# Layer-normalised two-window attention, routed expert layers and a convolution block

A Trainium2 kernel in raw Bass, and a series of changes to it. Each change is traced through the code, then its result is given.

The kernel gives each of the five engines its own instruction stream and orders them with named semaphores. The sync engine loads `x_sb`, weights and constants and fills three rotating `q_stack`/`k_stack` buffers, while GPSIMD clears buffers, raises variances to the power -0.5 and issues the indirect gathers and scatters of the expert layers. The tensor engine projects, computes scores into PSUM banks 0 and 1 for the row maxima and into `st_ps` for the exponentials, and later runs the experts and the convolution. The vector engine takes statistics, maxima and routing decisions and adds results into `x_sb`; the scalar engine computes `Exp` and copies PSUM into SBUF. A bank or buffer is reused behind a semaphore wait that follows its last read.

## The inputs

The reference program's inputs, by name, type and shape:

~~~text
x: float32 [8, 128, 256]
ctx_2048: float32 [8, 128, 256]
L0_xattn_Wq: float32 [512, 256]
L0_xattn_Wk: float32 [256, 64]
L0_xattn_Wv: float32 [256, 64]
L0_xattn_Wsk: float32 [256, 64]
L0_xattn_Wsv: float32 [256, 64]
L0_xattn_Wo: float32 [256, 256]
L0_ffn_router_w: float32 [256, 16]
L0_ffn_W1: float32 [16, 256, 512]
L0_ffn_W2: float32 [16, 512, 256]
L1_xattn_ssm_kernel: float32 [16, 256]
L1_xattn_D: float32 [16]
L1_ffn_gate_w: float32 [256, 8]
L1_ffn_w_gate: float32 [8, 256, 176]
L1_ffn_w_up: float32 [8, 256, 176]
L1_ffn_w_down: float32 [8, 176, 256]
L1_ffn_sw_gate: float32 [256, 352]
L1_ffn_sw_up: float32 [256, 352]
L1_ffn_sw_down: float32 [352, 256]
~~~

## The kernel

This version passes the check below. Parts that the changes do not touch are left out, as marked.

~~~python
from contextlib import ExitStack
import numpy as np
import concourse.bass as bass
from concourse import mybir
F32 = mybir.dt.float32
BF16 = mybir.dt.bfloat16
I32 = mybir.dt.int32
U32 = mybir.dt.uint32
ALU = mybir.AluOpType
ACT = mybir.ActivationFunctionType
AX = mybir.AxisListType
P = 128
B = 8
D = 256
KD = D // P
T = B * P
H0 = 32
G0 = 8
HG = H0 // G0
HD = 8
SLOPE, NS, NQ = 48, 96, 99
WIN_SSM, WIN_ATT = 64, 32
SCALE = 1.0 / float(np.sqrt(HD))
NEG = -1e30
VC = 32
HC = 16
CW = 8
LC = 2 * P
TB = 4
EPS = 1e-5
BUFS = 3
LATE = 9
HALF = T // 2
MOE = [
    dict(E=16, W=512, rows=[128, 128, 128, 128]),
    dict(E=8, W=352, rows=[128, 48]),
]
for _m in MOE:
    _m["tiles"] = 2 * T // P + _m["E"] - 1
NT = MOE[0]["tiles"]
RAMP = P + 1 + 2 * B + NT
def build(nc, a, out, upto=99, dbg=None):
    with ExitStack() as ctx:
        def sb(name, shape, dt=F32):
            return ctx.enter_context(nc.sbuf_tensor(name, shape, dt))
        def sem(name):
            return ctx.enter_context(nc.semaphore(name))
        bank = [ctx.enter_context(nc.psum_tensor(f"bank{i}", [P, 512], F32)) for i in range(4)]
        st_ps = [ctx.enter_context(nc.psum_tensor(f"st_ps{i}", [P, 2, 512], F32)) for i in range(2)]
        banks = [bank[0], bank[1], bank[2], bank[3], st_ps[0][:, 0, :], st_ps[0][:, 1, :],
                 st_ps[1][:, 0, :], st_ps[1][:, 1, :]]
        def bk(i):
            return banks[i][:, :] if i < 4 else banks[i]
        qd = nc.dram_tensor("q_parts_by_row", [3, HD, H0, T], BF16, kind="Internal").ap()
        kd = nc.dram_tensor("k_parts_by_row", [6, HD, G0, 2, T], BF16, kind="Internal").ap()
        hd = nc.dram_tensor("rows", [T, D], F32, kind="Internal").ap()
        yd = nc.dram_tensor("results", [2 * T + NT * P, D], F32, kind="Internal").ap()
        kc = nc.dram_tensor("kernels_with_d", [HC, P - 1 + LC], F32, kind="Internal").ap()
        wall = sb("wall", [P, 16 * 2048])
        x_sb = sb("x_sb", [P, B, D])
        h_sb = sb("h_sb", [P, B, D])
        hT = sb("hT", [P, KD, T])
# ... lines 63 to 70 left out
        wk = wall[:, at_w + 1024:at_w + 1536].rearrange("p (c n) -> p c n", c=4)
        wv = wall[:, at_w + 1536:at_w + 1792].rearrange("p (c n) -> p c n", c=4)
        wo = sb("wo", [P, KD, D])
        masks = sb("masks", [P, 3, 512], BF16)
        identf = sb("identf", [P, P])
        identb = sb("identb", [P, P], BF16)
        tri = sb("tri", [P, P], BF16)
        onesb = sb("onesb", [P, P], BF16)
        ramp = sb("ramp", [P, RAMP])
# ... lines 80 to 110 left out
        def carve(n):
            at[0] += n
            assert at[0] <= 4608, at[0]
            return parts[:, at[0] - n: at[0]]
# ... lines 115 to 163 left out
        d_col = wall[0:HC, at_c + 384:at_c + 385]
        names = ("x_in const_in ctx_in proj_in late_in wo_in stack_zero h_out neg_set stats_done var_done rstd_done "
                 "h_done tr_done tr_copied qk_proj qk_copied qk_split v_proj v_copied half_copied half_turned "
                 "s_done s_reduced mT_done mneg_done m_split st_done exp_done pv_done v_ready norm_done "
                 "oT_done oT_copied wo_done x_added const_rows dve_chain pool_chain act_chain "
                 "lay1_in ctxl_in kv_done conv_done conv_used kpad_in kpad_done kpad_out convT_done back_done back_added "
                 "out_done sh_up sh_sil sh_act sh_tr sh_trc sh_dn sh_dn_used").split()
        S = {n: sem(n) for n in names}
        stack_in = [sem(f"stack_in_{p}") for p in range(BUFS)]
        parts_out = [sem(f"parts_out_{h}") for h in range(2)]
        m_in = [sem(f"m_in_{p}") for p in range(BUFS)]
        expert_in = sem("expert_in")
        toep_in = [sem(f"toep_in_{p}") for p in range(TB)]
        M = []
        for L in range(2):
            mn = ("logit_done logit_copied top_done prob_exp hot_done rank_done cnt_done places_done rows_done slot_done rows_in "
                  "xT_done xT_copied w1_done sil_done act_done hT_done hT_copied w2_done y_done combined").split()
            m = {n: sem(f"moe{L}_{n}") for n in mn}
            m["xin"] = [sem(f"moe{L}_xin{p}") for p in range(2)]
            m["stored"] = [sem(f"moe{L}_stored{p}") for p in range(2)]
            m["gathered"] = [sem(f"moe{L}_gathered{k}") for k in range(2)]
            M.append(m)
        block = ctx.enter_context(nc.Block())
        class Chain:
            def __init__(self, eng, s):
                self.eng, self.s, self.n, self.dyn = eng, s, 0, 0
            def link(self, ins):
                self.n += 1
                ins.then_inc(self.s, 1)
                self.eng.wait_ge(self.s, self.dyn + self.n)
        def stack_load(sp, b, p, wait=True):
            if wait:
                sp.wait_ge(S["s_done"], 16 * b - 15)
            ts = slice(P * b, P * b + P) if isinstance(b, int) else bass.ds(b * P, P)
            sp.dma_start(k_stack[p][0:6 * HD].rearrange("p g s t -> p (g s) t"),
                         kd[:, :, :, :, ts].rearrange("r d g s t -> (r d) (g s) t")).then_inc(stack_in[p], 16)
            for r0, n in ((0, 3), (24, 2), (40, 1)):
                sp.dma_start(q_stack[p][r0:r0 + HD * n, :].rearrange("p (h t) -> p h t", h=H0),
                             qd[0:n, :, :, ts].rearrange("j d h t -> (j d) h t")).then_inc(stack_in[p], 16)
        STACKED = 16 * 4
        def rows_out(sp, n):
            for b in range(0, B, 2):
                sp.wait_ge(S["h_done"], n * B + b + 2)
                sp.dma_start(hd[P * b:P * (b + 2), :].rearrange("(b p) d -> p b d", p=P), h_sb[:, b:b + 2, :]
                             ).then_inc(S["h_out"], 16)
        def results_in(sp, L):
            m, n = M[L], MOE[L]["tiles"]
            sp.wait_ge(m["stored"][0], 16 * ((n + 1) // 2))
            sp.wait_ge(m["stored"][1], 16 * (n // 2))
            for b in range(0, B, 4):
                for k in range(2):
                    sp.dma_start(y_in[k][:, b:b + 4, :],
                                 yd[T * k + P * b:T * k + P * (b + 4), :].rearrange("(b p) d -> p b d", p=P)
                                 ).then_inc(m["gathered"][b // 4], 16)
        @block.sync
        def _(sp):
            for b in range(B):
                sp.dma_start(x_sb[:, b, :], a["x"][b]).then_inc(S["x_in"], 16)
            sp.dma_start(identf[:, :], a["identf"]).then_inc(S["const_in"], 16)
            sp.dma_start(cT[:, :, :], a["ctx_d"]).then_inc(S["ctx_in"], 16)
            sp.dma_start(wq, a["wq"]).then_inc(S["proj_in"], 16)
            sp.dma_start(wk, a["wk"]).then_inc(S["proj_in"], 16)
            sp.dma_start(wv, a["wv"]).then_inc(S["proj_in"], 16)
            sp.dma_start(wo[:, :, :], a["wo"]).then_inc(S["late_in"], 16)
            sp.dma_start(masks[:, :, :], a["masks"]).then_inc(S["late_in"], 16)
            sp.dma_start(identb[:, :], a["identb"]).then_inc(S["late_in"], 16)
            sp.dma_start(router[:, :, :], a["router"]).then_inc(S["late_in"], 16)
            sp.dma_start(router1[:, :, :], a["gate_w"]).then_inc(S["late_in"], 16)
            sp.wait_ge(S["stack_zero"], 2)
            for p in range(BUFS):
                sp.dma_start(q_stack[p][SLOPE:SLOPE + 3, :], a["slope_rows"]).then_inc(S["const_rows"], 16)
                sp.dma_start(k_stack[p][SLOPE:SLOPE + 3], a["key_rows"][0:3]).then_inc(S["const_rows"], 16)
# ... lines 236 to 258 left out
            def experts(e, n):
                es = slice(e, e + n) if isinstance(e, int) else bass.ds(e, n)
                sp.dma_start(moe_w[0][:, es, :], a["w_moe0"][:, es, :]).then_inc(expert_in, 16)
            experts(0, 3)
            with sp.Fori(0, 2) as i:
                stack_load(sp, 2 + BUFS * i, 2)
                stack_load(sp, 3 + BUFS * i, 0)
                experts(3 * i + 3, 3)
                stack_load(sp, 4 + BUFS * i, 1)
            if upto < 1:
                return
            sp.wait_ge(S["pv_done"], 2 * B)
            experts(9, 3)
            if upto < 2:
                return
            rows_out(sp, 1)
            experts(12, 4)
            sp.wait_ge(S["x_added"], B)
            sp.dma_start(ctx_l, a["ctx_l"]).then_inc(S["ctxl_in"], 16)
            if upto < 3:
                return
            sp.wait_ge(M[0]["w2_done"], MOE[0]["tiles"])
            results_in(sp, 0)
            def toep_load(h, p, first=False):
                if not first:
                    sp.wait_ge(S["conv_done"], 2 * h - 6)
                src = bass.AP(tensor=kc.tensor, offset=h * (P - 1 + LC), ap=[[1, P], [1, LC]])
                sp.dma_start(toep[p], src).then_inc(toep_in[p], 16)
            for h in range(TB):
                toep_load(h, h, True)
            sp.dma_start(moe_w[1], a["w_moe1"]).then_inc(S["lay1_in"], 16)
            sp.dma_start(sgu, a["sgu"]).then_inc(S["lay1_in"], 16)
            sp.dma_start(sdn, a["sdn"]).then_inc(S["lay1_in"], 16)
            with sp.Fori(1, HC // TB) as i:
                for k in range(TB):
                    toep_load(TB * i + k, k)
            if upto < 4:
                return
            rows_out(sp, 3)
            results_in(sp, 1)
            for b in range(B):
                sp.wait_ge(M[1]["combined"], 2 * (b - b % 2) + 3 + b % 2)
                sp.dma_start(out[b], x_sb[:, b, :]).then_inc(S["out_done"], 16)
            sp.wait_ge(S["out_done"], 16 * B)
        NORM_PARTS = [(0, 0, B), (1, 0, B - 1), (1, B - 1, B), (2, 0, B // 2), (2, B // 2, B),
                      (3, 0, B // 2), (3, B // 2, B)]
        def pow_rstd(pool, n):
            for i, (norm, lo, hi) in enumerate(NORM_PARTS):
                if norm == n:
                    pool.wait_ge(S["var_done"], i + 1)
                    pool.tensor_tensor(rstd[:, lo:hi], vare[:, lo:hi], neghalf[:, lo:hi], ALU.pow
                                       ).then_inc(S["rstd_done"], 1)
        def moe_pool(pool, L):
            m, n = M[L], MOE[L]["tiles"]
            pool.wait_ge(S["h_out"], 16 * 4 * (L + 1))
            pool.wait_ge(m["slot_done"], 1)
            def gather(t):
                to, ready = (xt[t % 2], m["xin"][t % 2]) if L == 0 else (x_tiles[:, t, :], m["rows_in"])
                if L == 0 and t >= 2:
                    pool.wait_ge(m["xT_done"], t - 1)
                pool.indirect_dma_start(to, None, hd[:, :], bass.IndirectOffsetOnAxis(src_row[:, t:t + 1], 0)
                                        ).then_inc(ready, 16)
            def scatter(t):
                p = t % 2
                pool.wait_ge(m["y_done"], t + 1)
                pool.indirect_dma_start(yd[:, :], bass.IndirectOffsetOnAxis(dst_row[:, t:t + 1], 0), y_sb[p], None
                                        ).then_inc(m["stored"][p], 16)
            if L == 0:
                for t in range(3):
                    gather(t)
                for t in range(n):
                    if t + 3 < n:
                        gather(t + 3)
                    scatter(t)
            else:
                for t in range(n):
                    gather(t)
                for t in range(n):
                    scatter(t)
        @block.gpsimd
        def _(pool):
            pool.memset(neghalf[:, :], -0.5).then_inc(S["neg_set"], 1)
            pool.memset(onesb[:, :], 1.0).then_inc(S["neg_set"], 1)
            pool.memset(v_buf[:, :, :, :, HD + 1:VC], 0.0).then_inc(S["neg_set"], 1)
            pool.memset(v_buf[:, :, :, :, HD:HD + 1], 1.0).then_inc(S["neg_set"], 1)
            pool.memset(wall[:, att:at_k], 0.0).then_inc(S["stack_zero"], 1)
            pool.memset(wall[:, at_k:at_p], 0.0).then_inc(S["stack_zero"], 1)
            pool.dma_start(tri[:, :], a["tri"]).then_inc(S["wo_in"], 16)
            pool.dma_start(ramp[:, :], a["ramp"]).then_inc(S["wo_in"], 16)
            pool.wait_ge(S["neg_set"], 1)
            pow_rstd(pool, 0)
            pool.wait_ge(S["neg_set"], 4)
            def v_copy(b, p, first=False):
                if not first:
                    pool.wait_ge(S["pv_done"], 2 * b - 3)
                src = v_all[:, b] if isinstance(b, int) else v_all[:, bass.ds(b, 1)].rearrange("p o s g d -> p (o s) g d")
                pool.tensor_copy(v_buf[:, p, :, :, 0:HD], src).then_inc(S["v_ready"], 1)
            pool.wait_ge(S["v_copied"], 2 * B)
            v_copy(0, 0, True)
            v_copy(1, 1, True)
            with pool.Fori(0, 2) as i:
                for o in (2, 3, 4):
                    v_copy(o + BUFS * i, o % BUFS)
            if upto < 2:
                return
            pow_rstd(pool, 1)
            moe_pool(pool, 0)
            if upto < 3:
                return
            pool.wait_ge(S["ctxl_in"], 16)
            pool.wait_ge(M[0]["w2_done"], MOE[0]["tiles"])
            def products(h, p, first=False):
                if not first:
                    pool.wait_ge(S["conv_done"], 2 * (h - 1))
                cols = slice(CW * h, CW * h + CW) if isinstance(h, int) else bass.ds(h * CW, CW)
                for c in range(2):
                    k = ctx_l[:, c, :, cols]
                    pool.tensor_tensor(kv[p][:, c, :].rearrange("p (b i j) -> p b i j", b=B, i=CW),
                                       k.unsqueeze(3).to_broadcast([P, B, CW, CW]),
                                       k.unsqueeze(2).to_broadcast([P, B, CW, CW]),
                                       ALU.mult).then_inc(S["kv_done"], 1)
            products(0, 0, True)
            products(1, 1, True)
            pow_rstd(pool, 2)
            with pool.Fori(1, HC // 2) as i:
                products(2 * i, 0)
                products(2 * i + 1, 1)
            if upto < 4:
                return
            pow_rstd(pool, 3)
            moe_pool(pool, 1)
        UNITS = [4, 4, 4, 4, 0, 0, 0, 0]
        UNITS_FIRST = [10, 2, 2, 2, 0, 0, 0, 0]
        class Norm:
            def __init__(self, dve):
                self.dve, self.n_stats, self.n_var, self.n_h = dve, 0, 0, 0
            def statistics(self, b):
                self.dve.bn_stats(stats[:, b, :], x_sb[:, b, :]).then_inc(S["stats_done"], 1)
                self.n_stats += 1
            def variance(self):
                lo, hi = NORM_PARTS[self.n_var][1:]
                self.dve.wait_ge(S["stats_done"], self.n_stats)
                for b in range(lo, hi):
                    self.dve.bn_aggr(mv[:, b, :], stats[:, b, :]).then_inc(S["stats_done"], 1)
                self.n_stats += hi - lo
                self.dve.wait_ge(S["stats_done"], self.n_stats)
                self.dve.tensor_scalar(vare[:, lo:hi], mv[:, lo:hi, 1], EPS, None, ALU.add
                                       ).then_inc(S["var_done"], 1)
                self.n_var += 1
            def rescale(self):
                lo, hi = NORM_PARTS[self.n_h][1:]
                self.n_h += 1
                self.dve.wait_ge(S["rstd_done"], self.n_h)
                for b in range(lo, hi):
                    self.dve.tensor_scalar(h_sb[:, b, :], x_sb[:, b, :], mv[:, b, 0:1], rstd[:, b:b + 1],
                                           ALU.subtract, ALU.mult).then_inc(S["h_done"], 1)
        def add_and_norm(norm, add):
            for lo in (0, B // 2):
                add(lo, lo + B // 2)
                for b in range(lo, lo + B // 2):
                    norm.statistics(b)
                norm.variance()
                if lo:
                    norm.rescale()
            norm.rescale()
        def moe_vector(dve, chain, L):
            m, E, n = M[L], MOE[L]["E"], MOE[L]["tiles"]
            lg, ho, hb, ba = logits[:, :, 0:E], hot[:, :, :, 0:E], hotb[:, :, 0:E], base[:, :, 0:E]
            def over_e(ap):
                return ap.unsqueeze(2).to_broadcast([P, B, E])
            dve.wait_ge(S["wo_in"], 32)
            dve.wait_ge(m["logit_done"], B)
            src = bk(0)[:, 0:B * E].rearrange("p (b e) -> p b e", b=B)
# ... lines 432 to 441 left out
            for b in range(B):
                dve.max(top[:, b, :], logits[:, b, 0:E]).then_inc(m["top_done"], 1)
            dve.wait_ge(m["top_done"], B)
            for b in range(B):
# ... lines 446 to 453 left out
            for k in range(2):
                chain.link(dve.tensor_copy(idxf[:, k, :], topi[:, :, k]))
                chain.link(dve.tensor_tensor(ho[:, k], iota[:, 0:E].unsqueeze(1).to_broadcast([P, B, E]),
                                             over_e(idxf[:, k, :]), ALU.is_equal))
            dve.tensor_tensor(hb, ho[:, 0], ho[:, 1], ALU.add).then_inc(m["hot_done"], 1)
            if L == 0:
                dve.wait_ge(m["prob_exp"], 1)
# ... lines 461 to 517 left out
            chain.link(dve.scalar_tensor_tensor(by[5], by[2], -float(P), by[4], ALU.add, ALU.add))
            dve.tensor_scalar(src_row[:, 0:n], by[5], 0.0, None, ALU.max).then_inc(m["slot_done"], 1)
            if L == 1:
                shared_vector(dve)
# ... lines 522 to 531 left out
            def gate(t, j, p, first=False):
                dve.wait_ge(m["sil_done"], t + 1)
                if not first:
                    dve.wait_ge(m["hT_done"], t - 1)
                dve.tensor_tensor(act_h[p][:, 0:176], gs[p], bk(p)[:, 176:352], ALU.mult
                                  ).then_inc(m["act_done"], 1)
            def step(t, j, p, first=False, last=False):
                hT_copy(t, j, p, first)
                if L == 1 and not last:
                    gate(t + 1, j, 1 - p, first and p == 0)
# ... lines 542 to 549 left out
        def combine(dve, chain, L, lo, hi):
            m = M[L]
            for k in range(2):
                for b in range(lo, hi):
                    dve.wait_ge(m["gathered"][b // 4], 32)
                    if k == 1:
                        dve.wait_ge(m["combined"], lo + b + 1)
                    dve.scalar_tensor_tensor(x_sb[:, b, :], y_in[k][:, b, :], pw[:, k, b:b + 1],
                                             x_sb[:, b, :], ALU.mult, ALU.add).then_inc(m["combined"], 1)
            dve.wait_ge(m["combined"], 2 * hi)
        def shared_vector(dve):
# ... lines 561 to 568 left out
                    shared_add(dve, b - 1)
            shared_add(dve, B - 1)
        def shared_add(dve, b):
            dve.wait_ge(S["sh_dn"], b + 1)
            dve.tensor_tensor(x_sb[:, b, :], x_sb[:, b, :], bk(0)[:, 256:512], ALU.add
                              ).then_inc(S["sh_dn_used"], 1)
        @block.vector
        def _(dve):
            chain = Chain(dve, S["dve_chain"])
            dve.wait_ge(S["x_in"], 16 * B)
            norm = Norm(dve)
            for b in range(B):
                norm.statistics(b)
            norm.variance()
            norm.rescale()
            for u in range(6):
                hf, m = divmod(u, 3)
                ts = slice(HALF * hf, HALF * (hf + 1))
                part = [q_parts[:, j, m, ts] if m < 2 else k_parts[:, j, ts] for j in range(3)]
# ... lines 588 to 593 left out
                dve.wait_ge(S["v_proj"], u + 1)
                for b in range(4 * u, 4 * u + 4):
                    for s in range(2):
                        dve.tensor_copy(v_all[:, b, s, :, :],
                                        bk(6 + u)[:, P * (b % 4) + 64 * s: P * (b % 4) + 64 * s + 64]
                                        .rearrange("p (g d) -> p g d", g=G0)).then_inc(S["v_copied"], 1)
            dve.wait_ge(S["kpad_in"], 32)
            dve.tensor_tensor(kpad[:, P - 1:P], kpad[:, P - 1:P], d_col, ALU.add).then_inc(S["kpad_done"], 1)
            def reduce(b, p, u):
                dve.wait_ge(S["late_in"], 80)
                dve.wait_ge(S["s_done"], 16 * b + u + 1)
                for h in (2 * u, 2 * u + 1):
                    s = bk(u % 2)[:, 256 * (h % 2):256 * (h % 2) + 256]
                    ins = dve.tensor_tensor_reduce(s, s, masks[:, 0, 0:256], 1.0, -3e38, ALU.add, ALU.max,
                                                   mx[:, p, h:h + 1])
                ins.then_inc(S["s_reduced"], 1)
            def split_max(b, p):
                dve.wait_ge(S["mT_done"], b + 1)
                ins = dve.tensor_scalar(mneg[:, :], bk(3)[0:H0, 0:P], -1.0, None, ALU.mult)
                ins.then_inc(S["mneg_done"], 1)
                dve.wait_ge(S["mneg_done"], b + 1)
                chain.link(dve.tensor_copy(msplit[:, p, 0, :], mneg[:, :]))
                chain.link(dve.tensor_tensor(mres[:, :], mneg[:, :], msplit[:, p, 0, :], ALU.subtract))
                chain.link(dve.tensor_copy(msplit[:, p, 1, :], mres[:, :]))
                dve.tensor_tensor(msplit[:, p, 2, :], mres[:, :], msplit[:, p, 1, :],
                                  ALU.subtract).then_inc(S["m_split"], 1)
# ... lines 620 to 629 left out
            def add_attention(b):
                dve.wait_ge(S["wo_done"], b + 1)
                xb = x_sb[:, b, :] if isinstance(b, int) else x_sb[:, bass.ds(b, 1), :].rearrange("p o d -> p (o d)")
                dve.tensor_tensor(xb, xb, bk(3)[:, 256:512], ALU.add).then_inc(S["x_added"], 1)
            def count_in(b):
                dve.wait_ge(S["x_added"], b + 1)
                at_b = slice(b, b + 1) if isinstance(b, int) else bass.ds(b, 1)
                dve.bn_stats(stats[:, at_b, :].rearrange("p o s -> p (o s)"),
                             x_sb[:, at_b, :].rearrange("p o d -> p (o d)")).then_inc(S["stats_done"], 1)
            def body(b, i, o, first=False, last=False):
                pn = (o + 1) % BUFS
# ... lines 641 to 669 left out
            norm.n_stats += B - 1
            norm.variance()
            norm.rescale()
            normalise(7, 1)
            add_attention(7)
            dve.wait_ge(S["x_added"], B)
            norm.statistics(B - 1)
            norm.variance()
            norm.rescale()
            if upto < 2:
                return
            moe_vector(dve, chain, 0)
            add_and_norm(norm, lambda lo, hi: combine(dve, chain, 0, lo, hi))
            if upto < 3:
                return
            dve.wait_ge(S["wo_in"], 32)
            def weigh(h, p):
                cols = slice(CW * h, CW * h + CW) if isinstance(h, int) else bass.ds(h * CW, CW)
                pv = [prod[c].rearrange("p (b j i) -> p b j i", b=B, j=CW) for c in range(2)]
                for c in range(2):
                    dve.wait_ge(S["conv_done"], 2 * h + c + 1)
                    if not (isinstance(h, int) and h == 0):
                        dve.wait_ge(S["convT_done"], 2 * h - 1 + c)
                    q = hT[:, c, :].rearrange("p (b n) -> p b n", b=B)[:, :, cols]
                    y = bk(2 * p + c).rearrange("p (b i j) -> p b j i", b=B, i=CW)
                    dve.tensor_tensor(pv[c], y, q.unsqueeze(2).to_broadcast([P, B, CW, CW]), ALU.mult
                                      ).then_inc(S["conv_used"], 1)
                for c in range(2):
                    dve.wait_ge(S["conv_used"], 2 * h + c + 1)
                    dve.tensor_reduce(convT[:, c, :, cols], pv[c], AX.X, ALU.add).then_inc(S["convT_done"], 1)
            dve.wait_ge(S["tr_copied"], 3 * B)
            weigh(0, 0)
            weigh(1, 1)
            with dve.Fori(1, HC // 2) as i:
                weigh(2 * i, 0)
                weigh(2 * i + 1, 1)
            def add_conv(lo, hi):
                for b in range(lo, hi):
                    dve.wait_ge(S["back_done"], b + 1)
                    dve.tensor_tensor(x_sb[:, b, :], x_sb[:, b, :], bk(4 + b % 2)[:, 0:D], ALU.add
                                      ).then_inc(S["back_added"], 1)
                dve.wait_ge(S["back_added"], hi)
            add_and_norm(norm, add_conv)
            if upto < 4:
                return
            moe_vector(dve, chain, 1)
            for b in range(0, B, 2):
                combine(dve, chain, 1, b, b + 2)
        def copy_rows(act, n, batches=range(B)):
            for b in batches:
                act.wait_ge(S["tr_done"], n * B + b + 1)
                act.activation(hT[:, :, P * b:P * (b + 1)],
                               bk(6 + b % 2)[:, 0:2 * P].rearrange("p (c t) -> p c t", c=KD),
                               ACT.Copy).then_inc(S["tr_copied"], 1)
# ... lines 724 to 743 left out
            def stage(t, p, first=False):
                if not first:
                    act.wait_ge(m["xT_done"], t - 1)
                src = x_tiles[:, t, :] if isinstance(t, int) else x_tiles[:, bass.ds(t, 1), :].rearrange("p o d -> p (o d)")
                act.activation(xt[p], src, ACT.Copy).then_inc(m["xin"][p], 1)
            def xT_copy(t, j, p, first=False):
                act.wait_ge(m["xT_done"], t + 1)
                if not first:
                    act.wait_ge(m["w1_done"], t - 1)
                act.activation(xTs[p], bk(4 + p)[:, 0:D], ACT.Copy).then_inc(m["xT_copied"], 1)
# ... lines 754 to 763 left out
            def y_copy(t, j, p, first=False):
                act.wait_ge(m["w2_done"], t + 1)
                if not first:
                    act.wait_ge(m["stored"][p], 16 * j)
                act.activation(y_sb[p], bk(6 + p)[:, 0:D], ACT.Copy).then_inc(m["y_done"], 1)
# ... lines 769 to 793 left out
        def _(act):
# ... lines 795 to 803 left out
            def exps(b, g):
                act.wait_ge(S["st_done"], 8 * b + g + 1)
                if not (isinstance(b, int) and b == 0):
                    act.wait_ge(S["pv_done"], 2 * b - 1 + g // 4)
                act.activation(p_buf[g], st_ps[g % 2][:, :, :].rearrange("p s n -> p (s n)"), ACT.Exp
                               ).then_inc(S["exp_done"], 1)
            def m_rows(b, p):
                act.wait_ge(S["m_split"], b + 1)
                for r in range(3):
                    act.dma_start(q_stack[p][NS + r:NS + r + 1, :].rearrange("o (h t) -> o h t", h=H0),
                                   msplit[:, p, r, :]).then_inc(m_in[p], 16)
            def copy_half(b, hh, first=False):
                act.wait_ge(S["pv_done"], 2 * b + hh + 1)
                if not first:
                    act.wait_ge(S["half_turned"], 2 * b + hh)
                act.activation(half_T, bk(2), ACT.Copy).then_inc(S["half_copied"], 1)
            def copy_oT(b):
                act.wait_ge(S["oT_done"], b + 1)
                if not (isinstance(b, int) and b == 0):
                    act.wait_ge(S["wo_done"], b)
                act.activation(oTs[:, :, :].rearrange("p c t -> p (c t)"), bk(3)[:, 0:2 * P], ACT.Copy
                               ).then_inc(S["oT_copied"], 1)
# ... lines 826 to 837 left out
            body(0, 0, first=True)
            with act.Fori(0, 2) as i:
                for o in (1, 2, 3):
                    body(o + BUFS * i, o)
            body(7, 1, last=True)
            copy_half(7, 1)
            copy_rows(act, 1, range(4))
            copy_oT(7)
            copy_rows(act, 1, range(4, B))
            if upto < 2:
                return
            moe_scalar(act, 0)
            if upto < 3:
                return
            copy_rows(act, 2)
            if upto < 4:
                return
            copy_rows(act, 3)
            moe_scalar(act, 1)
        def turn_rows(pe, n, batches=range(B), after=None):
            for b in batches:
                pe.wait_ge(S["h_done"], n * B + b + 1)
                if n * B + b >= 2:
                    pe.wait_ge(S["tr_copied"], n * B + b - 1)
                for c in range(KD):
                    ins = pe.transpose(bk(6 + b % 2)[:, P * c:P * (c + 1)], h_sb[:, b, P * c:P * (c + 1)],
                                       identf[:, :])
                ins.then_inc(S["tr_done"], 1)
                if after and b >= 1:
                    after(b - 1)
        def logits_of(pe, L, b):
            E, rw = MOE[L]["E"], router if L == 0 else router1
            pe.wait_ge(S["tr_copied"], (1 + 2 * L) * B + b + 1)
            for c in range(KD):
                ins = pe.matmul(bk(0)[:, E * b:E * (b + 1)], hT[:, c, P * b:P * (b + 1)], rw[:, c, :],
                                start=(c == 0), stop=(c == KD - 1))
            ins.then_inc(M[L]["logit_done"], 1)
        def moe_tensor(pe, L):
            m, E, n = M[L], MOE[L]["E"], MOE[L]["tiles"]
            rows, W = MOE[L]["rows"], MOE[L]["W"]
            weights = moe_w[L]
            pe.wait_ge(S["wo_in"], 32)
            if L == 1:
                turn_rows(pe, 3, after=lambda b: logits_of(pe, 1, b))
# ... lines 882 to 898 left out
            for c in range(2 * B):
                pe.wait_ge(m["places_done"], B + 3 + max(0, c - B + 1))
                ins = pe.matmul(bk(3)[:, 0:2 * n].rearrange("p (v n) -> p v n", v=2), place_hot[:, c, :],
                                tile_rows[:, c, :, 0:n], start=(c == 0), stop=(c == 2 * B - 1))
# ... lines 903 to 908 left out
            def turn_x(t, j, p, first=False):
                pe.wait_ge(m["xin"][p], (16 if L == 0 else 1) * (j + 1))
                if not first:
                    pe.wait_ge(m["xT_copied"], t - 1)
                for c in range(KD):
                    ins = pe.transpose(bk(4 + p)[:, P * c:P * (c + 1)], xt[p][:, P * c:P * (c + 1)], identf[:, :])
                ins.then_inc(m["xT_done"], 1)
            def expert(t):
                col = et[0:1, t:t + 1] if isinstance(t, int) else et[0:1, bass.ds(t, 1)]
                return pe.value_load(col, min_val=0, max_val=E - 1)
# ... lines 919 to 927 left out
            def turn_h(t, j, p, first=False):
                pe.wait_ge(m["act_done"], t + 1)
                if not first:
                    pe.wait_ge(m["hT_copied"], (t - 1) * (1 + L))
                for c, r in enumerate(rows):
                    ins = pe.transpose(bk(2 + p)[0:r, P * c:P * (c + 1)], act_h[p][:, P * c:P * c + r], identf[:, :])
                ins.then_inc(m["hT_done"], 1)
# ... lines 935 to 991 left out
        def _(pe):
            def src(c):
                return cT[:, c, :] if c < 2 else hT[:, c - 2, :]
            def project(chunks):
                for u in range(6):
# ... lines 997 to 1003 left out
            pe.wait_ge(S["ctx_in"], 16)
            pe.wait_ge(S["proj_in"], 48)
            project([0, 1])
            pe.wait_ge(S["const_in"], 16)
            turn_rows(pe, 0)
            pe.wait_ge(S["tr_copied"], B)
            project([2, 3])
            for u in range(2):
                for b in range(4 * u, 4 * u + 4):
                    for s in range(2):
                        for c in range(2):
                            ins = pe.matmul(bk(6 + u)[:, P * (b % 4) + 64 * s:P * (b % 4) + 64 * s + 64],
                                            src(2 * s + c)[:, P * b:P * (b + 1)], wv[:, 2 * s + c, :],
                                            start=(c == 0), stop=(c == 1))
                ins.then_inc(S["v_proj"], 1)
            pe.wait_ge(S["late_in"], 80)
            pe.wait_ge(S["const_rows"], 16 * 3 * BUFS)
            pe.wait_ge(S["qk_copied"], 6)
            pe.wait_ge(S["v_copied"], 2 * B)
            def scores_q(b, p, u, first=False):
                if not (first and u < 2):
                    pe.wait_ge(S["s_reduced"], 16 * b + u - 1)
                o = bk(u % 2)
                for h in (2 * u, 2 * u + 1):
                    ins = pe.matmul(o[:, 256 * (h % 2):256 * (h % 2) + 256],
                                    q_stack[p][0:NS, P * h:P * (h + 1)],
                                    k_stack[p][0:NS, h // HG].rearrange("p s t -> p (s t)"),
                                    start=True, stop=True)
                ins.then_inc(S["s_done"], 1)
            def turn_max(b, p, first=False):
                pe.wait_ge(S["s_reduced"], 16 * b + 16)
                if not first:
                    if not (isinstance(b, int) and b == 1):
                        pe.wait_ge(S["x_added"], b - 1)
                    pe.wait_ge(S["mneg_done"], b)
                pe.transpose(bk(3)[0:H0, 0:P], mx[:, p, :], identf[:, :]).then_inc(S["mT_done"], 1)
            def scores_k(b, p, g, step, first=False):
                if step == 0 and not (first and g < 2):
                    pe.wait_ge(S["exp_done"], 8 * b + g - 1)
                s = step // 2
                if step % 2 == 0:
                    pe.matmul(st_ps[g % 2][:, s, :], identb[:, :], masks[:, 1 + s, :], start=True, stop=False)
                    return
                ins = pe.matmul(st_ps[g % 2][:, s, :], k_stack[p][0:NQ, g, s, :],
                                q_stack[p][0:NQ, 512 * g:512 * (g + 1)], start=False, stop=True)
                if s == 1:
                    ins.then_inc(S["st_done"], 1)
# ... lines 1051 to 1062 left out
            def turn_half(b, hh):
                pe.wait_ge(S["half_copied"], 2 * b + hh + 1)
                for j in range(HG):
                    ins = pe.transpose(bk(2)[:, P * j:P * (j + 1)], half_T[:, P * j:P * (j + 1)], identf[:, :])
                ins.then_inc(S["half_turned"], 1)
            def turn_o(b):
                pe.wait_ge(S["norm_done"], 2 * b + 2)
                pe.wait_ge(S["mneg_done"], b + 2 if not (isinstance(b, int) and b == B - 1) else B)
                for c in range(KD):
                    ins = pe.transpose(bk(3)[:, P * c:P * (c + 1)],
                                       onorm[:, 16 * c:16 * c + 16, :].rearrange("p h d -> p (h d)"), identf[:, :])
                ins.then_inc(S["oT_done"], 1)
            def project_o(b):
                pe.wait_ge(S["oT_copied"], b + 1)
                for c in range(KD):
                    ins = pe.matmul(bk(3)[:, 256:512], oTs[:, c, :], wo[:, c, :], start=(c == 0), stop=(c == 1))
                ins.then_inc(S["wo_done"], 1)
# ... lines 1080 to 1122 left out
            def next_rows(lo, hi):
                turn_rows(pe, 1, range(lo, hi), lambda b: logits_of(pe, 0, b))
            next_rows(0, 2)
            turn_half(7, 1)
            next_rows(2, 4)
            turn_o(7)
            next_rows(4, 6)
            project_o(7)
            next_rows(6, 8)
            if upto < 2:
                return
            moe_tensor(pe, 0)
            if upto < 3:
                return
            turn_rows(pe, 2)
            def convolve(h, i, k, first=False):
                p = k % 2
                pe.wait_ge(toep_in[k], 16 * (i + 1))
                pe.wait_ge(S["kv_done"], 2 * h + 2)
                if not first:
                    pe.wait_ge(S["conv_used"], 2 * h - 2)
                pe.matmul(bk(2 * p), toep[k][:, 0:P], kv[p][:, 0, :], start=True, stop=True
                          ).then_inc(S["conv_done"], 1)
                pe.matmul(bk(2 * p + 1), toep[k][:, P:2 * P], kv[p][:, 0, :], start=True, stop=False)
                pe.matmul(bk(2 * p + 1), toep[k][:, 0:P], kv[p][:, 1, :], start=False, stop=True
                          ).then_inc(S["conv_done"], 1)
# ... lines 1149 to 1151 left out
                for k in range(TB):
                    convolve(TB * i + k, i, k)
            pe.wait_ge(S["convT_done"], 2 * HC)
            for b in range(B):
                if b >= 2:
                    pe.wait_ge(S["back_added"], b - 1)
                for c in range(2):
                    ins = pe.transpose(bk(4 + b % 2)[:, P * c:P * (c + 1)], convT[:, c, b, :], identf[:, :])
                ins.then_inc(S["back_done"], 1)
            if upto < 4:
                return
            moe_tensor(pe, 1)
def constants():
    bf = np.dtype("bfloat16")
    c = {}
    c["identf"] = np.eye(P, dtype=np.float32)
    c["identb"] = np.eye(P).astype(bf)
    q, k = np.arange(P)[:, None], np.arange(P)[None, :]
    ssm = np.where((q - k >= 0) & (q - k < WIN_SSM), 0.0, NEG)
    att = np.where((q - k >= 0) & (q - k < WIN_ATT), 0.0, NEG)
    c["masks"] = np.stack([np.concatenate([ssm, att, ssm, att], 1), np.tile(ssm.T, (1, 4)),
                           np.tile(att.T, (1, 4))], 1).astype(bf)
    c["tri"] = (np.arange(P)[:, None] < np.arange(P)[None, :]).astype(bf)
    rows, one = np.arange(P)[:, None], np.ones((P, 1))
    c["ramp"] = np.concatenate([one * np.arange(P), rows, one * (np.arange(2 * B) + 1),
                                2 * T + P + P * np.arange(NT) + rows], 1).astype(np.float32)
    slopes = np.power(np.float32(2.0), -8.0 * np.arange(H0, dtype=np.float32) / H0).astype(np.float32)
    parts, left = [], slopes.copy()
    for _ in range(3):
        parts.append(left.astype(bf))
        left = left - parts[-1].astype(np.float32)
    c["slope_rows"] = np.stack([np.repeat(s, P) for s in parts]).astype(bf)
    pos = np.arange(P) - P // 2
    c["key_rows"] = np.concatenate([np.tile(pos, (3, G0, 2, 1)), np.ones((3, G0, 2, P))]).astype(bf)
    return c
def layouts(i):
    f = {k: np.asarray(v) for k, v in i.items()}
    ctx = f["ctx_2048"]
    w = {"x": f["x"]}
    def chunked(m, rows=P):
        return m.reshape(-1, rows, m.shape[-1]).transpose(1, 0, 2)
    w["ctx_d"] = ctx.reshape(T, KD, P).transpose(2, 1, 0)
    w["ctx_l"] = ctx.reshape(B, P, 2, P)[:, :, :, ::-1].transpose(3, 2, 0, 1)
# ... lines 1195 to 1217 left out
def kernel(**inputs):
# ... lines 1219 to 1222 left out
    aps = {k: nc.dram_tensor(f"in_{k}", v.shape, mybir.dt.from_np(v.dtype), kind="ExternalInput").ap()
           for k, v in arrays.items()}
    out = nc.dram_tensor("out", (B, P, D), F32, kind="ExternalOutput").ap()
# ... lines 1226 to 1229 left out
~~~

## The check

Each version is built for the chip and then run in the instruction-level simulator with its race detector on. The run must end, and the outputs must be finite and agree with the reference within bounds. A version can fail by a data race (a PSUM bank conflict among them), a semaphore race, a deadlock, NaN or inf, wrong values, a read of memory that it has not written, or a refusal by the build. The simulator fills memory that was never written with NaN and refuses most reads of bytes that still belong to an earlier tile.

## Change 1, to the kernel above

~~~diff
--- before.py
+++ after.py
@@ -1024,11 +1024,12 @@
                 if not (first and u < 2):
                     pe.wait_ge(S["s_reduced"], 16 * b + u - 1)
                 o = bk(u % 2)
+                pe.matmul(o, identb[:, :], masks[:, 0, :], start=True, stop=True)
                 for h in (2 * u, 2 * u + 1):
                     ins = pe.matmul(o[:, 256 * (h % 2):256 * (h % 2) + 256],
                                     q_stack[p][0:NS, P * h:P * (h + 1)],
                                     k_stack[p][0:NS, h // HG].rearrange("p s t -> p (s t)"),
-                                    start=True, stop=True)
+                                    start=False, stop=True, skip_group_check=True)
                 ins.then_inc(S["s_done"], 1)
             def turn_max(b, p, first=False):
                 pe.wait_ge(S["s_reduced"], 16 * b + 16)
~~~

`scores_q` now first writes the mask into the PSUM bank with an identity matmul, and the two head matmuls accumulate onto it with `start=False`. Two things are to be checked: whether the columns of `masks[:, 0, :]` line up with both heads' scores and are added rather than overwritten, and whether `mx` is still the right maximum when `reduce` adds `masks[:, 0, 0:256]` as well.

`masks[:, 0, :]` is `np.concatenate([ssm, att, ssm, att], 1)`, with the query on the partition. Head `h` writes 256 columns from `256 * (h % 2)`, and its keys are flattened as `s t`, 2 by 128, so each head meets one `ssm` and one `att` block. The mask matmul with `start=True` covers all 128 partitions and 512 columns and sets their written bits. The Trainium skill's PSUM page says that a matmul without the first flag adds where the bit is set, so both heads add to the mask. The new matmul stands behind the same `s_reduced` wait as the heads, and `pe.wait_ge(S["late_in"], 80)` covers the five loads, `masks` and `identb` among them.

`reduce` then adds `[ssm, att]` once more. Permitted columns gain 0; masked columns go from about -1e30 to about -2e30, still finite in fp32. Both windows permit `q - k` equal to 0, so every row keeps a permitted score above them, and `mx` holds the same maximum.

Verdict: it passes the check.

Result: the version passed the check.

## Change 2, on top of change 1

~~~diff
--- before.py
+++ after.py
@@ -39,7 +39,7 @@
     _m["tiles"] = 2 * T // P + _m["E"] - 1
 NT = MOE[0]["tiles"]
 RAMP = P + 1 + 2 * B + NT
-def build(nc, a, out, upto=99, dbg=None):
+def build(nc, a, out):
     with ExitStack() as ctx:
         def sb(name, shape, dt=F32):
             return ctx.enter_context(nc.sbuf_tensor(name, shape, dt))
@@ -265,18 +265,12 @@
                 stack_load(sp, 3 + BUFS * i, 0)
                 experts(3 * i + 3, 3)
                 stack_load(sp, 4 + BUFS * i, 1)
-            if upto < 1:
-                return
             sp.wait_ge(S["pv_done"], 2 * B)
             experts(9, 3)
-            if upto < 2:
-                return
             rows_out(sp, 1)
             experts(12, 4)
             sp.wait_ge(S["x_added"], B)
             sp.dma_start(ctx_l, a["ctx_l"]).then_inc(S["ctxl_in"], 16)
-            if upto < 3:
-                return
             sp.wait_ge(M[0]["w2_done"], MOE[0]["tiles"])
             results_in(sp, 0)
             def toep_load(h, p, first=False):
@@ -292,8 +286,6 @@
             with sp.Fori(1, HC // TB) as i:
                 for k in range(TB):
                     toep_load(TB * i + k, k)
-            if upto < 4:
-                return
             rows_out(sp, 3)
             results_in(sp, 1)
             for b in range(B):
@@ -359,12 +351,8 @@
             with pool.Fori(0, 2) as i:
                 for o in (2, 3, 4):
                     v_copy(o + BUFS * i, o % BUFS)
-            if upto < 2:
-                return
             pow_rstd(pool, 1)
             moe_pool(pool, 0)
-            if upto < 3:
-                return
             pool.wait_ge(S["ctxl_in"], 16)
             pool.wait_ge(M[0]["w2_done"], MOE[0]["tiles"])
             def products(h, p, first=False):
@@ -383,8 +371,6 @@
             with pool.Fori(1, HC // 2) as i:
                 products(2 * i, 0)
                 products(2 * i + 1, 1)
-            if upto < 4:
-                return
             pow_rstd(pool, 3)
             moe_pool(pool, 1)
         UNITS = [4, 4, 4, 4, 0, 0, 0, 0]
@@ -600,13 +586,10 @@
             dve.wait_ge(S["kpad_in"], 32)
             dve.tensor_tensor(kpad[:, P - 1:P], kpad[:, P - 1:P], d_col, ALU.add).then_inc(S["kpad_done"], 1)
             def reduce(b, p, u):
-                dve.wait_ge(S["late_in"], 80)
                 dve.wait_ge(S["s_done"], 16 * b + u + 1)
-                for h in (2 * u, 2 * u + 1):
-                    s = bk(u % 2)[:, 256 * (h % 2):256 * (h % 2) + 256]
-                    ins = dve.tensor_tensor_reduce(s, s, masks[:, 0, 0:256], 1.0, -3e38, ALU.add, ALU.max,
-                                                   mx[:, p, h:h + 1])
-                ins.then_inc(S["s_reduced"], 1)
+                dve.tensor_reduce(mx[:, p, 2 * u:2 * u + 2],
+                                  bk(u % 2).rearrange("p (h k) -> p h k", h=2), AX.X, ALU.max
+                                  ).then_inc(S["s_reduced"], 1)
             def split_max(b, p):
                 dve.wait_ge(S["mT_done"], b + 1)
                 ins = dve.tensor_scalar(mneg[:, :], bk(3)[0:H0, 0:P], -1.0, None, ALU.mult)
@@ -676,12 +659,8 @@
             norm.statistics(B - 1)
             norm.variance()
             norm.rescale()
-            if upto < 2:
-                return
             moe_vector(dve, chain, 0)
             add_and_norm(norm, lambda lo, hi: combine(dve, chain, 0, lo, hi))
-            if upto < 3:
-                return
             dve.wait_ge(S["wo_in"], 32)
             def weigh(h, p):
                 cols = slice(CW * h, CW * h + CW) if isinstance(h, int) else bass.ds(h * CW, CW)
@@ -710,8 +689,6 @@
                                       ).then_inc(S["back_added"], 1)
                 dve.wait_ge(S["back_added"], hi)
             add_and_norm(norm, add_conv)
-            if upto < 4:
-                return
             moe_vector(dve, chain, 1)
             for b in range(0, B, 2):
                 combine(dve, chain, 1, b, b + 2)
@@ -844,14 +821,8 @@
             copy_rows(act, 1, range(4))
             copy_oT(7)
             copy_rows(act, 1, range(4, B))
-            if upto < 2:
-                return
             moe_scalar(act, 0)
-            if upto < 3:
-                return
             copy_rows(act, 2)
-            if upto < 4:
-                return
             copy_rows(act, 3)
             moe_scalar(act, 1)
         def turn_rows(pe, n, batches=range(B), after=None):
@@ -1130,11 +1101,7 @@
             next_rows(4, 6)
             project_o(7)
             next_rows(6, 8)
-            if upto < 2:
-                return
             moe_tensor(pe, 0)
-            if upto < 3:
-                return
             turn_rows(pe, 2)
             def convolve(h, i, k, first=False):
                 p = k % 2
@@ -1159,8 +1126,6 @@
                 for c in range(2):
                     ins = pe.transpose(bk(4 + b % 2)[:, P * c:P * (c + 1)], convT[:, c, b, :], identf[:, :])
                 ins.then_inc(S["back_done"], 1)
-            if upto < 4:
-                return
             moe_tensor(pe, 1)
 def constants():
     bf = np.dtype("bfloat16")
~~~

The `upto` parameter and its early returns are removed, and `reduce` becomes one `tensor_reduce` maximum per bank, without the mask add or the `late_in` wait. Two things are to be checked: whether `bk(u % 2)` holds masked scores of both heads once `s_done` reaches the awaited count, and whether everything the vector engine reads is still ordered after its load without its `late_in` wait.

In the version it starts from, `scores_q` writes 512 mask columns with `start=True`, then two heads add to 256 columns each, and only the second head's matmul raises `s_done`. Matmuls complete in program order, as the Trainium skill's TensorE page states, so the count `16 * b + u + 1` means mask and both heads are in the bank. The view with `h=2` gives two maxima for `mx[:, p, 2 * u:2 * u + 2]`; 16 calls fill 32 heads. `s_reduced` still rises once per call, as the tensor engine's waits need. Without the second mask add, masked columns stay near -1e30 and cannot win.

`late_in` counts five loads: `wo`, `masks`, `identb`, `router` and `router1`. The new `reduce` reads only the bank. The tensor engine passes `pe.wait_ge(S["late_in"], 80)` before its first `scores_q`, so any `s_done` count already follows all five.

The default `upto=99` takes no return, and `out[b]` is stored only past the sync engine's last guard, so removing the returns drops no needed instruction.

Verdict: it passes the check.

Result: the version passed the check.

## Change 3, on top of change 2

~~~diff
--- before.py
+++ after.py
@@ -561,7 +561,7 @@
         @block.vector
         def _(dve):
             chain = Chain(dve, S["dve_chain"])
-            dve.wait_ge(S["x_in"], 16 * B)
+            dve.wait_ge(S["x_in"], 16 * B // 2)
             norm = Norm(dve)
             for b in range(B):
                 norm.statistics(b)
~~~

The vector engine's opening wait on `x_in` is lowered from `16 * B` to `16 * B // 2`, with the loads of `x_sb` unchanged. Two things are to be checked: whether an `x_in` count of 64 means that every block of `x_sb` read by `norm.statistics` has landed, and whether any later wait orders the reads of `x_sb` in `rescale` after all eight loads.

Eight `sp.dma_start(x_sb[:, b, :], a["x"][b])` loads each add 16 to `x_in`, 128 in all, and nothing on the sync queue waits between them. The vector engine now passes at 64 and runs `norm.statistics(b)` for all eight blocks. The Trainium skill's DMA page says that each of a load's engines posts its own +1 when its share lands, and that an intermediate value does not tell which bytes have landed. Eight engines finishing all eight loads make 64 while the other eight have written nothing. Loads landing one after another also make 64 after four, with blocks 4 to 7 outstanding. Different sets of loads can therefore satisfy this one wait.

`rescale` reads `x_sb` again behind `rstd_done`. That is raised after `var_done`, which follows `stats_done`, a count of the vector engine's own `bn_stats` and `bn_aggr`. No link of that chain counts a load.

The unordered reads of `x_sb` are a second fault. The ambiguous wait stands ahead of the first of them and is met first.

Verdict: it fails with a semaphore race.

Result: the version failed with a semaphore race.

~~~text
SemaphoreRace: DVE (I-833) waits for semaphore $100 x_in >= 64, which can be met by SP (I-52) (incremented it to 16), SP (I-53) (incremented it to 32), SP (I-54) (incremented it to 48), SP (I-55) (incremented it to 64) and also by SP (I-56) (incremented it to 80), SP (I-57) (incremented it to 96), SP (I-58) (incremented it to 112), SP (I-59) (incremented it to 128): on hardware the wait may pass after either.
~~~

## Change 4, on top of change 2

~~~diff
--- before.py
+++ after.py
@@ -995,12 +995,11 @@
                 if not (first and u < 2):
                     pe.wait_ge(S["s_reduced"], 16 * b + u - 1)
                 o = bk(u % 2)
-                pe.matmul(o, identb[:, :], masks[:, 0, :], start=True, stop=True)
                 for h in (2 * u, 2 * u + 1):
                     ins = pe.matmul(o[:, 256 * (h % 2):256 * (h % 2) + 256],
                                     q_stack[p][0:NS, P * h:P * (h + 1)],
                                     k_stack[p][0:NS, h // HG].rearrange("p s t -> p (s t)"),
-                                    start=False, stop=True, skip_group_check=True)
+                                    start=True, stop=True)
                 ins.then_inc(S["s_done"], 1)
             def turn_max(b, p, first=False):
                 pe.wait_ge(S["s_reduced"], 16 * b + 16)
~~~

`scores_q` drops the identity matmul that wrote the mask, and each head's matmul starts its own group with `start=True`; `reduce` stays a plain maximum. Two things are to be checked: whether the second head's `start=True` leaves the first head's scores intact in the bank, and whether a maximum in `mx` over unmasked scores keeps the later `exps` and normalisation in range.

Each head is now one matmul with `start=True` on its own 256 columns. The Trainium skill's PSUM page says the first flag clears written bits over the bank and leaves the data. The first head's scores are already complete and no later matmul adds to them, so they survive the second head's start.

`reduce` takes the maximum over all 256 columns, and now none of them is masked. Rows `SLOPE` to `SLOPE + 2` add slope times position, with `pos` from -64 to 63 and a slope of 1 for head 0. Query 0 may see only key 0 in either window, yet the maximum also covers key 127, whose position term is 127 higher. `m_rows` places the negated maximum in rows 96 to 98, which `scores_k` contracts on top of the mask.

The position terms alone leave key 0 an exponent of -127. The smallest positive fp32 is about exp(-103), so its exponential is 0; masked keys near -1e30 also give 0. The ones column of `v_buf` then sums to a denominator of 0, whose reciprocal is not finite.

Verdict: it produces NaN or inf.

Result: the version produced NaN or inf.

~~~text
NonfiniteError: rden has 480 nonfinite elements, 2.9296875%
~~~

## Change 5, on top of change 2

~~~diff
--- before.py
+++ after.py
@@ -181,7 +181,7 @@
             m = {n: sem(f"moe{L}_{n}") for n in mn}
             m["xin"] = [sem(f"moe{L}_xin{p}") for p in range(2)]
             m["stored"] = [sem(f"moe{L}_stored{p}") for p in range(2)]
-            m["gathered"] = [sem(f"moe{L}_gathered{k}") for k in range(2)]
+            m["gathered"] = [sem(f"moe{L}_gathered{i}") for i in range(B // 2)]
             M.append(m)
         block = ctx.enter_context(nc.Block())
         class Chain:
@@ -210,20 +210,22 @@
             m, n = M[L], MOE[L]["tiles"]
             sp.wait_ge(m["stored"][0], 16 * ((n + 1) // 2))
             sp.wait_ge(m["stored"][1], 16 * (n // 2))
-            for b in range(0, B, 4):
+            for b in range(0, B, 2):
                 for k in range(2):
-                    sp.dma_start(y_in[k][:, b:b + 4, :],
-                                 yd[T * k + P * b:T * k + P * (b + 4), :].rearrange("(b p) d -> p b d", p=P)
-                                 ).then_inc(m["gathered"][b // 4], 16)
+                    sp.dma_start(y_in[k][:, b:b + 2, :],
+                                 yd[T * k + P * b:T * k + P * (b + 2), :].rearrange("(b p) d -> p b d", p=P)
+                                 ).then_inc(m["gathered"][b // 2], 16)
         @block.sync
         def _(sp):
-            for b in range(B):
-                sp.dma_start(x_sb[:, b, :], a["x"][b]).then_inc(S["x_in"], 16)
-            sp.dma_start(identf[:, :], a["identf"]).then_inc(S["const_in"], 16)
             sp.dma_start(cT[:, :, :], a["ctx_d"]).then_inc(S["ctx_in"], 16)
             sp.dma_start(wq, a["wq"]).then_inc(S["proj_in"], 16)
             sp.dma_start(wk, a["wk"]).then_inc(S["proj_in"], 16)
-            sp.dma_start(wv, a["wv"]).then_inc(S["proj_in"], 16)
+            for b in range(0, B, 2):
+                sp.dma_start(x_sb[:, b:b + 2, :], a["x"][b:b + 2].rearrange("b p d -> p b d")).then_inc(S["x_in"], 16)
+            sp.dma_start(identf[:, :], a["identf"]).then_inc(S["const_in"], 16)
+            sp.dma_start(wv, a["wv"]).then_inc(S["const_in"], 16)
+            sp.dma_start(tri[:, :], a["tri"]).then_inc(S["wo_in"], 16)
+            sp.dma_start(ramp[:, :], a["ramp"]).then_inc(S["wo_in"], 16)
             sp.dma_start(wo[:, :, :], a["wo"]).then_inc(S["late_in"], 16)
             sp.dma_start(masks[:, :, :], a["masks"]).then_inc(S["late_in"], 16)
             sp.dma_start(identb[:, :], a["identb"]).then_inc(S["late_in"], 16)
~~~

Loads on the sync engine are reordered and regrouped, `x_sb` and `y_in` arrive two blocks per DMA, and `gathered` grows to four semaphores per layer. Two things are to be checked: whether the totals now reached by `x_in`, `proj_in`, `const_in` and `wo_in` satisfy their waits and cover the data read after them, and whether `combine`, waiting on `gathered[b // 4]`, waits for block `b`.

GPSIMD still issues `pool.dma_start(tri[:, :], a["tri"])` and the `ramp` load, 32 on `wo_in`. The sync engine now issues the same two, making 64 against waits for 32. Before its `tri` load GPSIMD has six memsets, the sync engine nine loads, and neither has a wait. The Trainium skill's DMA page says only a waited completion semaphore orders two DMAs, so two unordered writes to `tri` are in flight: a data race. Both carry the same bytes, but two `tri` loads alone can meet a wait for 32 with `ramp` still missing.

Other totals break too. `x_in` reaches 64 against `16 * B` = 128, and `proj_in` 32 against 48, so the vector and tensor engines would stall. Those waits do not hold back either `tri` load, so the race is met first.

`gathered[b // 2]` now counts two blocks, while `combine` waits on `gathered[b // 4]`. Blocks 2 and 3 wait for the pair 0 and 1, and blocks 4 to 7 for the pair 2 and 3. Only blocks 0 and 1 wait for their own data.

Verdict: it fails with a data race.

Result: the version failed with a data race.

~~~text
RaceCondition: Single-core race (core 0)
WRITE(tri) without proper synchronization with prior op WRITE(tri) that updates wo_in to 16, but this WRITE only waited on wo_in >= 0. Both are SDMA packets (numbered per (queue, engine) ring, over the whole run, in the order their producers registered them): prior is packets on SWDGE queue 0 (qPoolDynamic) engines 0,1,2,3,4,5,6,7,8,9,10,11,12,13,14,15 (#0 on engine 0); current is packets on HWDGE queue of SP (qSPDynamicHW) engines 0,1,2,3,4,5,6,7,8,9,10,11,12,13,14,15 (#9 on engine 0): different DMA queues, and nothing but a waited semaphore orders packets across queues. Remedy: wait the earl [cut]
[cut]
~~~
